# A change to a kernel

A Trainium2 kernel in Tile for eight cores. Each change is traced through the code before it is run; then its result is given, and at the end why.

## The inputs

From the reference program:

~~~python
kernel_name = 'mk_adaln_ffn_d1_seqx_r4_022e07'
_drawn_inputs = setup_float32
def setup_float32(seed: int=0):
    np.random.seed(seed)
    _w = jnp.asarray
    def _rec_inputs():
        import jax
        import jax.numpy as jnp
        _rk = jax.random.key(0)
        x = -8.015e-05 + 0.9999 * jax.random.normal(jax.random.fold_in(_rk, 1), (16, 256, 512), jnp.float32)
        _lenS = 256 - jax.random.randint(jax.random.fold_in(_rk, 7), (16,), 0, max(1, 256 // 4) + 1, jnp.int32)
        _lenS2 = 256 - jax.random.randint(jax.random.fold_in(_rk, 8), (16,), 0, max(1, 256 // 4) + 1, jnp.int32)
        cond_1024 = 0.00191187 + 0.999416 * jax.random.normal(jax.random.fold_in(_rk, 11), (16, 256), jnp.float32)
        return (x, cond_1024)
    x, cond_1024 = _rec_inputs()
    def _L0_cond_setup():
        import jax, jax.numpy as jnp
        import numpy as np
        B, N, V_DIM, Q_DIM = (64, 100, 512, 256)
        key = jax.random.key(0)
        k1, k2, k3, k4 = jax.random.split(key, 4)
        v = jax.random.normal(k1, (B, N, V_DIM), dtype=jnp.float32)
        q = jax.random.normal(k2, (B, Q_DIM), dtype=jnp.float32)
        W3 = jax.random.normal(k3, (Q_DIM, V_DIM), dtype=jnp.float32) * (1.0 / np.sqrt(Q_DIM))
        b3 = jnp.zeros((V_DIM,), dtype=jnp.float32)
        W2 = jax.random.normal(k4, (V_DIM, V_DIM), dtype=jnp.float32) * (1.0 / np.sqrt(V_DIM))
        b2 = jnp.zeros((V_DIM,), dtype=jnp.float32)
        return {'v': v, 'q': q, 'W3': W3, 'b3': b3, 'W2': W2, 'b2': b2}
    _L0_cond_all = _L0_cond_setup()
    _L0_cond_in = {k: v for k, v in _L0_cond_all.items() if k in ('W3', 'b3', 'W2', 'b2')}
    del _L0_cond_all
    def _L0_ffn_setup():
        import jax, jax.numpy as jnp
        import numpy as np
        def ternary_quantize(t, threshold, scale):
            return jnp.where(t > threshold, scale, jnp.where(t < -threshold, -scale, 0.0)).astype(t.dtype)
        key = jax.random.key(0)
        k1, k2, k3 = jax.random.split(key, 3)
        B, S, D = (4, 1024, 512)
        x = jax.random.normal(k1, (B, S, D), dtype=jnp.float32)
        weight = jax.random.normal(k2, (D, D), dtype=jnp.float32) * 0.02
        rram_variation = jax.random.normal(k3, (D, D), dtype=jnp.float32) * 0.05
        return {'x': x, 'weight': weight, 'rram_variation': rram_variation}
    _L0_ffn_all = _L0_ffn_setup()
    _L0_ffn_in = {k: v for k, v in _L0_ffn_all.items() if k in ('weight', 'rram_variation')}
    del _L0_ffn_all
    return {'x': x, 'cond_1024': cond_1024, 'L0_cond_W3': _L0_cond_in['W3'], 'L0_cond_b3': _L0_cond_in['b3'], 'L0_cond_W2': _L0_cond_in['W2'], 'L0_cond_b2': _L0_cond_in['b2'], 'L0_ffn_weight': _L0_ffn_in['weight'], 'L0_ffn_rram_variation': _L0_ffn_in['rram_variation']}
def setup_float32(seed=0):
    import zlib
    import numpy as np
    out = dict(_drawn_inputs(seed))
    spreads = {'L0_cond_b3': (0.0, 0.1), 'L0_cond_b2': (0.0, 2.0)}
    factors = {}
    for name, (base, spread) in spreads.items():
        noise = np.random.default_rng([zlib.crc32(name.encode()), seed]).standard_normal(out[name].shape)
        drawn = base * np.exp(spread * noise) if base else spread * noise
        out[name] = jnp.asarray(drawn.astype(out[name].dtype))
    for name, factor in factors.items():
        out[name] = (out[name] * factor).astype(out[name].dtype)
    return out
def setup_inputs():
    return {k: jnp.asarray(v).astype(jnp.bfloat16) for k, v in setup_float32(0).items()}
~~~

## The kernel

This version passes the check below.

~~~python
from concourse import bass, mybir
from concourse.libnrt import (
    PhysicalAddress,
    get_dma_mask_from_physical,
    logical_to_physical_core_id,
)
from concourse.masks import make_identity
BF = mybir.dt.bfloat16
F32 = mybir.dt.float32
F16 = mybir.dt.float16
ALU = mybir.AluOpType
ACT = mybir.ActivationFunctionType
ENG = mybir.EngineType
ARMS = 128
TH_W, SC_W = 0.2, 0.6
N_WARM = 5
K_ORDER = ((1, 2, 3, 0), (0, 1, 2, 3))
T0, T1, T2, T3 = (0, 0), (0, 1), (1, 0), (1, 1)
WRITES = (
    (T0, (0, 1, 1)), (T0, (1, 2, 1)), (T0, (2, 3, 1)), (T0, (4, 5, 1)), (T0, (5, 7, 1)), (T1, (0, 1, 1)),
    (T0, (3, 8, 4)), (T1, (1, 2, 1)), (T1, (2, 5, 2)), (T1, (5, 7, 1)), (T2, (0, 1, 1)), (T1, (3, 8, 4)),
    (T2, (1, 2, 1)), (T2, (2, 5, 2)), (T2, (5, 7, 1)), (T3, (0, 2, 1)), (T2, (3, 8, 4)), (T3, (4, 6, 1)),
    (T3, (2, 7, 4)), (T3, (3, 8, 4)),
)
HALVED = (1, 2, 4)
REMOTE = [w for w in WRITES if w[1] != (0, 1, 1)]
def input_shard_spec():
    chip = ("core_a", "core_b", "hbm")
    quad = ("core_b", "hbm")
    return {
        "x": (chip, None, None),
        "cond_1024": ("core_a", None),
        "L0_cond_W3": (None, quad),
        "L0_cond_b3": (quad,),
        "L0_ffn_weight": (quad, None),
        "L0_ffn_rram_variation": (quad, None),
    }
def _peers(arm):
    r = arm.logical % 8
    first = arm.logical - r
    phys = [
        logical_to_physical_core_id(first + k, arm.node_id_4, trn_type="TRN2")
        for k in range(8)
    ]
    return r, phys
def _send(cc, arm, copies):
    transfers = []
    share = 16 // len(copies)
    for n, (src, dsts) in enumerate(copies):
        mask = ((1 << share) - 1) << (share * n)
        targets = []
        for phys, ap, sem in dsts:
            mask &= get_dma_mask_from_physical(arm.pa.phys, phys)
            pa = PhysicalAddress.from_phys(phys)
            targets.append(bass.Dst(ap, rid=pa.rid, pnc=pa.pnc, write_sem=sem.sem))
        transfers.append(
            bass.RemoteDMATransfer(
                dma_engine_mask=mask, srcs=[bass.Src(src)], dsts=targets, alu_op=bass.HOSTGEN_ALU_COPY
            )
        )
    cc.remote_dma_fused(transfers)
def _sem_index(rank, tile):
    return next(n for n, (t, rs) in enumerate(REMOTE) if t == tile and rank in range(*rs))
def kernel(tc, ins, outs):
    with tc.manual_schedule(engines={ENG.PE, ENG.DVE, ENG.Activation, ENG.SP, ENG.Pool}):
        _kernel(tc, ins, outs[0])
def _kernel(tc, ins, out):
    nc = tc.nc
    out_v = out[:, :, :].rearrange("(r b) (p j) f -> b p r j f", r=8, j=2)
    with (
        tc.sbuf_pool(name="sb", bufs=1) as sb,
        tc.psum_pool(name="psx", bufs=2) as psx,
        tc.psum_pool(name="psh", bufs=4) as psh,
        tc.psum_pool(name="psy", bufs=2) as psy,
    ):
        wT = [sb.tile([128, 4, 2, 128], BF, name=f"wT{h}") for h in range(2)]
        recv = [sb.tile([128, 8, 2, 512], BF, name=f"recv{b}") for b in range(2)]
        qe = sb.tile([128, 4, 2], F32, name="qe")
        ld = _loads(nc, sb, ins)
        with tc.collective(
            replica_groups=[list(range(8))],
            shared_outs=[t[:] for t in wT + recv + [qe]],
            sems=5 + len(REMOTE),
        ) as cc:
            _body(tc, nc, cc, sb, psx, psh, psy, wT, recv, qe, ld, out_v)
def _loads(nc, sb, ins):
    x, cond = ins["x"], ins["cond_1024"]
    W3, b3 = ins["L0_cond_W3"], ins["L0_cond_b3"]
    W2, b2 = ins["L0_cond_W2"], ins["L0_cond_b2"]
    w_sb = sb.tile([128, 512], BF, name="w_sb")
    r_sb = sb.tile([128, 512], BF, name="r_sb")
    cond_sb = sb.tile([8, 256], BF, name="cond_sb")
    b3_sb = sb.tile([1, 128], BF, name="b3_sb")
    b2_sb = sb.tile([4, 128], BF, name="b2_sb")
    W3_sb = sb.tile([128, 2, 128], BF, name="W3_sb")
    x_sb = [[sb.tile([128, 512], BF, name=f"x_sb{b}_{j}") for j in range(2)] for b in range(2)]
    W2_sb = [sb.tile([128, 512], BF, name=f"W2_sb{k}") for k in range(4)]
    x_v = [x[b].rearrange("(p j) f -> j p f", j=2) for b in range(2)]
    nc.sync.dma_start(out=w_sb[:], in_=ins["L0_ffn_weight"][:, :])
    nc.scalar.dma_start(out=r_sb[:], in_=ins["L0_ffn_rram_variation"][:, :])
    nc.sync.dma_start(out=W3_sb[:], in_=W3[:, :].rearrange("(p k) d -> p k d", k=2))
    for j in range(2):
        nc.sync.dma_start(out=x_sb[0][j][:], in_=x_v[0][j])
    for k in K_ORDER[0][:3]:
        nc.sync.dma_start(out=W2_sb[k][:], in_=W2[k * 128 : (k + 1) * 128, :])
    nc.sync.dma_start(out=b2_sb[:], in_=b2[:].rearrange("(c p) -> c p", p=128))
    zero = sb.tile([128, 512], BF, name="zero")
    nc.vector.memset(zero[:], 0.0)
    nc.gpsimd.dma_start(out=cond_sb[:], in_=cond[:, :])
    nc.gpsimd.dma_start(out=b3_sb[:], in_=b3[:].unsqueeze(0))
    ident = sb.tile([128, 128], BF, name="ident")
    make_identity(nc, ident[:])
    return w_sb, r_sb, cond_sb, b3_sb, b2_sb, W3_sb, x_sb, W2_sb, ident, zero, x_v[1], W2
def _body(tc, nc, cc, sb, psx, psh, psy, wT, recv, qe, ld, out_v):
    w_sb, r_sb, cond_sb, b3_sb, b2_sb, W3_sb, x_sb, W2_sb, ident, zero, x_v1, W2 = ld
    qsem, wsem, csem, osem = cc.sems[0], cc.sems[1:3], cc.sems[3:5], cc.sems[5:]
    osb = [recv[b][:, 0, :, :] for b in range(2)]
    avg = sb.tile([128, 1], BF, name="avg")
    nc.vector.memset(avg[:], 1.0 / 256.0)
    id_w = sb.tile([128, 128], F16, name="id_w")
    id_r = sb.tile([128, 128], BF, name="id_r")
    nc.vector.tensor_scalar(id_w[:], ident[:], 0.5 * SC_W, None, ALU.mult)
    nc.vector.tensor_scalar(id_r[:], ident[:], 0.5, None, ALU.mult)
    warm = sb.tile([128, 1], F32, name="warm")
    nc.scalar.activation(warm[:], avg[:], ACT.Identity)
    pz = psh.tile([128, 512], F32, name="pz", tag="ph")
    def keep_warm(cols):
        nc.tensor.matmul(pz[:, :cols], lhsT=zero[:, :128], rhs=zero[:, :cols], start=True, stop=True)
    for _ in range(N_WARM):
        keep_warm(512)
    for _ in range(2):
        keep_warm(128)
    mine = [sb.tile([128, 2, 128], BF, name=f"mine{h}") for h in range(2)]
    tern = [sb.tile([128, 256], F16, name=f"tern{h}") for h in range(2)]
    pw = [psh.tile([128, 2, 128], F32, name=f"pw{h}", tag="ph") for h in range(2)]
    pos = [sb.tile([128, 256], F16, name=f"pos{h}") for h in range(2)]
    neg = [sb.tile([128, 256], F16, name=f"neg{h}") for h in range(2)]
    half = [w_sb[:, h * 256 : (h + 1) * 256] for h in range(2)]
    nc.vector.tensor_scalar(pos[0][:], half[0], TH_W, None, ALU.is_gt)
    nc.vector.tensor_scalar(neg[0][:], half[0], -TH_W, None, ALU.is_lt)
    nc.vector.tensor_scalar(pos[1][:], half[1], TH_W, None, ALU.is_gt)
    nc.vector.tensor_tensor(tern[0][:], pos[0][:], neg[0][:], ALU.subtract)
    nc.vector.tensor_scalar(neg[1][:], half[1], -TH_W, None, ALU.is_lt)
    def prep_ternary(h):
        for i in range(2):
            nc.tensor.matmul(
                pw[h][:, i, :], lhsT=tern[h][:, i * 128 : (i + 1) * 128], rhs=id_w[:], start=(i == 0), stop=False,
                skip_group_check=True,
            )
    def prep_rram(h):
        for i in range(2):
            nc.tensor.matmul(
                pw[h][:, i, :], lhsT=r_sb[:, (2 * h + i) * 128 : (2 * h + i + 1) * 128], rhs=id_r[:],
                start=False, stop=True, skip_group_check=True,
            )
        nc.scalar.copy(mine[h][:], pw[h][:])
    pc = psy.tile([128, 16], BF, name="pc", tag="y")
    cond_v = cond_sb[:].rearrange("b (p k) -> b k p", k=2)
    for k in range(2):
        nc.tensor.transpose(pc[:, 8 * k : 8 * k + 8], cond_v[:, k, :], ident[:8, :8])
    condT = sb.tile([128, 2, 8], BF, name="condT")
    nc.vector.tensor_copy(condT[:], pc[:].rearrange("p (k b) -> p k b", k=2))
    k = K_ORDER[0][3]
    nc.vector.memset(W2_sb[k][:, 0:1], 0.0)
    nc.sync.dma_start(out=W2_sb[k][:], in_=W2[k * 128 : (k + 1) * 128, :])
    pb3 = psy.tile([128, 1], BF, name="pb3", tag="y")
    nc.tensor.transpose(pb3[:], b3_sb[:], ident[:1, :1])
    b3T = sb.tile([128, 1], F32, name="b3T")
    nc.vector.tensor_copy(b3T[:], pb3[:])
    nc.vector.tensor_tensor(tern[1][:], pos[1][:], neg[1][:], ALU.subtract)
    prep_ternary(0)
    pq = psy.tile([128, 8], F32, name="pq", tag="y")
    for k in range(2):
        nc.tensor.matmul(pq[:], lhsT=W3_sb[:, k, :], rhs=condT[:, k, :], start=(k == 0), stop=(k == 1))
    qmine = sb.tile([128, 8], F32, name="qmine")
    prep_rram(0)
    nc.vector.tensor_scalar(qmine[:], pq[:], b3T[:], 0.0, ALU.add, ALU.max)
    nc.vector.memset(x_sb[1][0][:, 0:1], 0.0)
    nc.sync.dma_start(out=x_sb[1][0][:], in_=x_v1[0])
    def transpose_x(b, dst, j, cs):
        for c in cs:
            nc.tensor.transpose(dst[:, c, :], x_sb[b][j][:, c * 128 : (c + 1) * 128], ident[:])
    def sum_x(b):
        pm = psy.tile([128, 4], F32, name=f"pm{b}", tag="y")
        for c in range(4):
            for j in range(2):
                nc.tensor.matmul(
                    pm[:, c : c + 1], lhsT=x_sb[b][j][:, c * 128 : (c + 1) * 128],
                    rhs=avg[:], start=(j == 0), stop=(j == 1),
                )
        mean = sb.tile([128, 4], F32, name=f"mean{b}")
        nc.vector.tensor_copy(mean[:], pm[:])
        return mean
    def px_tiles():
        return [psx.tile([128, 4, 128], BF, name=f"px{j}", tag="px") for j in range(2)]
    px = [px_tiles()]
    transpose_x(0, px[0][0], 0, (1, 2, 3))
    mean = [sum_x(0)]
    prep_ternary(1)
    prep_rram(1)
    for arm in tc.SwitchCoreId([ENG.Pool], n=ARMS):
        r, phys = _peers(arm)
        q = r % 4
        quad = phys[r - q : r - q + 4]
        _send(cc, arm, [(qmine[:, 2 * i : 2 * i + 2], [(quad[i], qe[:, q, :], qsem)]) for i in range(4)])
        for h in range(2):
            dst = wT[h][:, q, :, :]
            near = [(quad[q], dst, wsem[h]), (quad[q ^ 1], dst, wsem[h])]
            far = [(quad[q ^ 2], dst, csem[h])]
            for dsts in ((near, far), (far, near))[h]:
                _send(cc, arm, [(mine[h][:], dsts)])
        for h in range(2):
            got = wT[h][:, q ^ 2, :, :]
            cc.wait_inc(csem[h], 16, acquire=[got])
            _send(cc, arm, [(got, [(quad[q ^ 1], got, wsem[h])])])
    cc.wait_inc(qsem, 16, acquire=[qe[:]])
    for h in range(2):
        cc.wait_inc(wsem[h], 48, acquire=[wT[h][:]])
    xsT = [
        [[sb.tile([128, 128], F16, name=f"xsT{b}_{c}_{j}") for j in range(2)] for c in range(4)]
        for b in range(2)
    ]
    hq = [[sb.tile([128, 2, 128], BF, name=f"hq{t}_{g}") for g in range(2)] for t in range(4)]
    th = sb.tile([128, 4], F32, name="th")
    def scale_x(b):
        px_0 = psh.tile([128, 1, 128], BF, name="px_0", tag="ph") if b == 0 else px[b][0]
        transpose_x(b, px_0, 0, (0,))
        transpose_x(b, px[b][1], 1, range(4))
        mq = sb.tile([128, 4], F32, name=f"mq{b}")
        nc.vector.tensor_tensor(mq[:], mean[b][:], qe[:, :, b], ALU.mult)
        for c in K_ORDER[0]:
            nc.vector.tensor_scalar(
                xsT[b][c][0][:], (px[b][0] if c else px_0)[:, c, :], mean[b][:, c : c + 1], qe[:, c, b : b + 1], ALU.add, ALU.mult
            )
        for c in K_ORDER[1]:
            nc.scalar.activation(
                xsT[b][c][1][:], px[b][1][:, c, :], ACT.Identity, bias=mq[:, c : c + 1], scale=qe[:, c, b : b + 1]
            )
            if (b, c) == (0, 0):
                nc.scalar.copy(x_sb[1][1][:, 0:1], zero[:, 0:1])
                nc.sync.dma_start(out=x_sb[1][1][:], in_=x_v1[1])
    ph = {}
    def gemm1(t, ks, by_k):
        b, j = divmod(t, 2)
        order = K_ORDER[t % 2]
        if 0 in ks:
            ph[t] = [psh.tile([128, 2, 128], F32, name="ph") for _ in range(2)]
        ks = [order[n] for n in ks]
        def mm(o, k):
            nc.tensor.matmul(
                ph[t][o // 2][:, o % 2, :], lhsT=W2_sb[k][:, o * 128 : (o + 1) * 128], rhs=xsT[b][k][j][:],
                start=(k == order[0] and (o % 2 == 0 or not by_k)), stop=(k == order[-1]),
                skip_group_check=True,
            )
        for k, o in [(k, o) for k in ks for o in range(4)] if by_k else [(k, o) for o in range(4) for k in ks]:
            mm(o, k)
    def quantize(t):
        for g in range(2):
            nc.vector.tensor_tensor(
                hq[t][g][:], ph[t][g][:],
                th[:, 2 * g : 2 * g + 2].unsqueeze(2).to_broadcast([128, 2, 128]), ALU.is_gt,
            )
    py = {}
    def gemm2_begin(t, on_act):
        b, j = divmod(t, 2)
        pool, tag = (psx, "px") if t == 3 else (psy, "y")
        py[t] = [pool.tile([128, 256], F32, name="py", tag=tag) for g in range(2)]
        for g in on_act:
            nc.tensor.matmul(
                py[t][g][:], lhsT=ident[:], rhs=x_sb[b][j][:, g * 256 : (g + 1) * 256], start=True, stop=False
            )
    def gemm2(t, on_act, order):
        b, j = divmod(t, 2)
        for g, k in order:
            nc.tensor.matmul(
                py[t][g][:].rearrange("p (a b) -> p a b", a=2), lhsT=hq[t][k // 2][:, k % 2, :],
                rhs=wT[k // 2][:, 2 * g : 2 * g + 2, k % 2, :],
                start=(k == 0 and g not in on_act), stop=(k == 3),
            )
            if k < 3:
                continue
            cols = slice(g * 256, (g + 1) * 256)
            if g in on_act:
                nc.scalar.copy(osb[b][:, j, cols], py[t][g][:])
            else:
                nc.vector.tensor_tensor(osb[b][:, j, cols], py[t][g][:], x_sb[b][j][:, cols], ALU.add)
    by_half = [[(g, k) for g in range(2) for k in (2 * h, 2 * h + 1)] for h in range(2)]
    by_col = [(g, k) for g in range(2) for k in range(4)]
    scale_x(0)
    gemm1(0, (0, 1), True)
    pb = psy.tile([128, 4], BF, name="pb", tag="y")
    nc.tensor.transpose(pb[:], b2_sb[:], ident[:4, :4])
    nc.vector.tensor_scalar(th[:], pb[:], -1.0 / 256.0, 0.33 / 256.0, ALU.mult, ALU.add)
    gemm1(0, (2, 3), True)
    quantize(0)
    gemm2_begin(0, (0,))
    gemm1(1, range(2), True)
    gemm2(0, (0,), by_half[0])
    gemm2(0, (0,), by_half[1])
    gemm1(1, range(2, 4), True)
    quantize(1)
    px.append(px_tiles())
    transpose_x(1, px[1][0], 0, (1, 2, 3))
    mean.append(sum_x(1))
    scale_x(1)
    for t in (1, None, 2, 3):
        if t is None:
            for u in (2, 3):
                gemm1(u, range(4), False)
                quantize(u)
            continue
        gemm2_begin(t, (1,))
        gemm2(t, (1,), by_col)
    for arm in tc.SwitchCoreId([ENG.Pool, ENG.SP], n=ARMS):
        r, phys = _peers(arm)
        if r:
            for t in range(4):
                b, j = divmod(t, 2)
                sem = osem[_sem_index(r, (b, j))]
                for cols in (slice(0, 256), slice(256, 512)) if t == 0 and r in HALVED else (slice(0, 512),):
                    _send(cc, arm, [(osb[b][:, j, cols], [(phys[0], recv[b][:, r, j, cols], sem)])])
            continue
        for (b, j), ranks in WRITES:
            senders = [s for s in range(*ranks) if s]
            if senders:
                inc = sum(get_dma_mask_from_physical(phys[s], phys[0]).bit_count() for s in senders)
                halves = 2 if (b, j) == T0 and ranks[0] in HALVED else 1
                got = recv[b][:, slice(senders[0], *ranks[1:]), j, :]
                cc.wait_inc(osem[REMOTE.index(((b, j), ranks))], inc * halves, acquire=[got])
            nc.sync.dma_start(out=out_v[b, :, slice(*ranks), j, :], in_=recv[b][:, slice(*ranks), j, :])
~~~

## The check

Each version is built for the chip and then run in the instruction-level simulator with its race detector on. The run must end, and the outputs must be finite and agree with the reference within bounds. A version can fail by a data race, a semaphore race, a deadlock, NaN or inf, wrong values, a read of memory that it has not written, or a refusal by the build. The simulator fills memory that was never written with NaN and refuses most reads of bytes that still belong to an earlier tile. Tile gives a tile its slot at its first write; tiles of one tag take their slots in the order in which the code first writes them, while other ready work may be reordered; a deadlock over slots is found when the kernel is built.

## Change 1, to the kernel above

~~~diff
--- before.py
+++ after.py
@@ -103,11 +103,11 @@
         nc.sync.dma_start(out=x_sb[0][j][:], in_=x_v[0][j])
     for k in K_ORDER[0][:3]:
         nc.sync.dma_start(out=W2_sb[k][:], in_=W2[k * 128 : (k + 1) * 128, :])
-    nc.sync.dma_start(out=b2_sb[:], in_=b2[:].rearrange("(c p) -> c p", p=128))
     zero = sb.tile([128, 512], BF, name="zero")
     nc.vector.memset(zero[:], 0.0)
     nc.gpsimd.dma_start(out=cond_sb[:], in_=cond[:, :])
     nc.gpsimd.dma_start(out=b3_sb[:], in_=b3[:].unsqueeze(0))
+    nc.gpsimd.dma_start(out=b2_sb[:], in_=b2[:].rearrange("(c p) -> c p", p=128))
     ident = sb.tile([128, 128], BF, name="ident")
     make_identity(nc, ident[:])
     return w_sb, r_sb, cond_sb, b3_sb, b2_sb, W3_sb, x_sb, W2_sb, ident, zero, x_v[1], W2
@@ -144,16 +144,16 @@
     def prep_ternary(h):
         for i in range(2):
             nc.tensor.matmul(
-                pw[h][:, i, :], lhsT=tern[h][:, i * 128 : (i + 1) * 128], rhs=id_w[:], start=(i == 0), stop=False,
+                pw[h][:, i, :], lhsT=tern[h][:, i * 128 : (i + 1) * 128], rhs=id_w[:], start=False, stop=True,
                 skip_group_check=True,
             )
+        nc.scalar.copy(mine[h][:], pw[h][:])
     def prep_rram(h):
         for i in range(2):
             nc.tensor.matmul(
                 pw[h][:, i, :], lhsT=r_sb[:, (2 * h + i) * 128 : (2 * h + i + 1) * 128], rhs=id_r[:],
-                start=False, stop=True, skip_group_check=True,
-            )
-        nc.scalar.copy(mine[h][:], pw[h][:])
+                start=(i == 0), stop=False, skip_group_check=True,
+            )
     pc = psy.tile([128, 16], BF, name="pc", tag="y")
     cond_v = cond_sb[:].rearrange("b (p k) -> b k p", k=2)
     for k in range(2):
@@ -168,15 +168,15 @@
     b3T = sb.tile([128, 1], F32, name="b3T")
     nc.vector.tensor_copy(b3T[:], pb3[:])
     nc.vector.tensor_tensor(tern[1][:], pos[1][:], neg[1][:], ALU.subtract)
+    prep_rram(0)
     prep_ternary(0)
     pq = psy.tile([128, 8], F32, name="pq", tag="y")
     for k in range(2):
         nc.tensor.matmul(pq[:], lhsT=W3_sb[:, k, :], rhs=condT[:, k, :], start=(k == 0), stop=(k == 1))
     qmine = sb.tile([128, 8], F32, name="qmine")
-    prep_rram(0)
     nc.vector.tensor_scalar(qmine[:], pq[:], b3T[:], 0.0, ALU.add, ALU.max)
-    nc.vector.memset(x_sb[1][0][:, 0:1], 0.0)
-    nc.sync.dma_start(out=x_sb[1][0][:], in_=x_v1[0])
+    prep_rram(1)
+    prep_ternary(1)
     def transpose_x(b, dst, j, cs):
         for c in cs:
             nc.tensor.transpose(dst[:, c, :], x_sb[b][j][:, c * 128 : (c + 1) * 128], ident[:])
@@ -194,10 +194,16 @@
     def px_tiles():
         return [psx.tile([128, 4, 128], BF, name=f"px{j}", tag="px") for j in range(2)]
     px = [px_tiles()]
-    transpose_x(0, px[0][0], 0, (1, 2, 3))
+    transpose_x(0, px[0][0], 0, (1,))
     mean = [sum_x(0)]
-    prep_ternary(1)
-    prep_rram(1)
+    pb = psy.tile([128, 4], BF, name="pb", tag="y")
+    nc.tensor.transpose(pb[:], b2_sb[:], ident[:4, :4])
+    th = sb.tile([128, 4], F32, name="th")
+    nc.vector.tensor_scalar(th[:], pb[:], -1.0 / 256.0, 0.33 / 256.0, ALU.mult, ALU.add)
+    transpose_x(0, px[0][0], 0, (2, 3))
+    px_0 = psh.tile([128, 1, 128], BF, name="px_0", tag="ph")
+    transpose_x(0, px_0, 0, (0,))
+    transpose_x(0, px[0][1], 1, range(4))
     for arm in tc.SwitchCoreId([ENG.Pool], n=ARMS):
         r, phys = _peers(arm)
         q = r % 4
@@ -221,29 +227,32 @@
         for b in range(2)
     ]
     hq = [[sb.tile([128, 2, 128], BF, name=f"hq{t}_{g}") for g in range(2)] for t in range(4)]
-    th = sb.tile([128, 4], F32, name="th")
     def scale_x(b):
-        px_0 = psh.tile([128, 1, 128], BF, name="px_0", tag="ph") if b == 0 else px[b][0]
-        transpose_x(b, px_0, 0, (0,))
-        transpose_x(b, px[b][1], 1, range(4))
         mq = sb.tile([128, 4], F32, name=f"mq{b}")
-        nc.vector.tensor_tensor(mq[:], mean[b][:], qe[:, :, b], ALU.mult)
-        for c in K_ORDER[0]:
+        on_dve = [(c, 0) for c in K_ORDER[0]]
+        on_act = [(c, 1) for c in K_ORDER[1]]
+        if b == 0:
+            on_act.insert(0, on_dve.pop())
+        for n, (c, j) in enumerate(on_dve):
             nc.vector.tensor_scalar(
-                xsT[b][c][0][:], (px[b][0] if c else px_0)[:, c, :], mean[b][:, c : c + 1], qe[:, c, b : b + 1], ALU.add, ALU.mult
-            )
-        for c in K_ORDER[1]:
+                xsT[b][c][j][:], px[b][j][:, c, :], mean[b][:, c : c + 1], qe[:, c, b : b + 1], ALU.add, ALU.mult
+            )
+            if n == 0:
+                nc.vector.tensor_tensor(mq[:], mean[b][:], qe[:, :, b], ALU.mult)
+            if (b, n) == (0, 1):
+                nc.vector.memset(x_sb[1][0][:, 0:1], 0.0)
+                for i in range(2):
+                    nc.sync.dma_start(out=x_sb[1][i][:], in_=x_v1[i])
+        for c, j in on_act:
+            src = px[b][j][:, c, :] if (b, j) != (0, 0) else px_0[:, c, :]
             nc.scalar.activation(
-                xsT[b][c][1][:], px[b][1][:, c, :], ACT.Identity, bias=mq[:, c : c + 1], scale=qe[:, c, b : b + 1]
-            )
-            if (b, c) == (0, 0):
-                nc.scalar.copy(x_sb[1][1][:, 0:1], zero[:, 0:1])
-                nc.sync.dma_start(out=x_sb[1][1][:], in_=x_v1[1])
+                xsT[b][c][j][:], src, ACT.Identity, bias=mq[:, c : c + 1], scale=qe[:, c, b : b + 1]
+            )
     ph = {}
-    def gemm1(t, ks, by_k):
+    def gemm1(t, ks, by_k, os=range(4)):
         b, j = divmod(t, 2)
         order = K_ORDER[t % 2]
-        if 0 in ks:
+        if 0 in ks and 0 in os:
             ph[t] = [psh.tile([128, 2, 128], F32, name="ph") for _ in range(2)]
         ks = [order[n] for n in ks]
         def mm(o, k):
@@ -252,13 +261,14 @@
                 start=(k == order[0] and (o % 2 == 0 or not by_k)), stop=(k == order[-1]),
                 skip_group_check=True,
             )
-        for k, o in [(k, o) for k in ks for o in range(4)] if by_k else [(k, o) for o in range(4) for k in ks]:
+        for k, o in [(k, o) for k in ks for o in os] if by_k else [(k, o) for o in os for k in ks]:
             mm(o, k)
-    def quantize(t):
-        for g in range(2):
+    def quantize(t, gs=(0, 1), width=2):
+        for o in [o for g in gs for o in range(2 * g, 2 * g + 2, width)]:
+            cut = slice(o % 2, o % 2 + width)
             nc.vector.tensor_tensor(
-                hq[t][g][:], ph[t][g][:],
-                th[:, 2 * g : 2 * g + 2].unsqueeze(2).to_broadcast([128, 2, 128]), ALU.is_gt,
+                hq[t][o // 2][:, cut, :], ph[t][o // 2][:, cut, :],
+                th[:, o : o + width].unsqueeze(2).to_broadcast([128, width, 128]), ALU.is_gt,
             )
     py = {}
     def gemm2_begin(t, on_act):
@@ -284,33 +294,34 @@
                 nc.scalar.copy(osb[b][:, j, cols], py[t][g][:])
             else:
                 nc.vector.tensor_tensor(osb[b][:, j, cols], py[t][g][:], x_sb[b][j][:, cols], ALU.add)
-    by_half = [[(g, k) for g in range(2) for k in (2 * h, 2 * h + 1)] for h in range(2)]
+    by_half = [(g, k) for h in range(2) for g in range(2) for k in (2 * h, 2 * h + 1)]
     by_col = [(g, k) for g in range(2) for k in range(4)]
+    by_row = [(g, k) for k in range(4) for g in range(2)]
     scale_x(0)
-    gemm1(0, (0, 1), True)
-    pb = psy.tile([128, 4], BF, name="pb", tag="y")
-    nc.tensor.transpose(pb[:], b2_sb[:], ident[:4, :4])
-    nc.vector.tensor_scalar(th[:], pb[:], -1.0 / 256.0, 0.33 / 256.0, ALU.mult, ALU.add)
-    gemm1(0, (2, 3), True)
-    quantize(0)
-    gemm2_begin(0, (0,))
-    gemm1(1, range(2), True)
-    gemm2(0, (0,), by_half[0])
-    gemm2(0, (0,), by_half[1])
-    gemm1(1, range(2, 4), True)
+    gemm1(0, range(4), True)
+    quantize(0, width=1)
+    gemm2_begin(0, (1,))
+    gemm2(0, (1,), by_row)
+    gemm1(1, range(4), True)
     quantize(1)
     px.append(px_tiles())
     transpose_x(1, px[1][0], 0, (1, 2, 3))
     mean.append(sum_x(1))
+    transpose_x(1, px[1][0], 0, (0,))
+    transpose_x(1, px[1][1], 1, range(4))
     scale_x(1)
-    for t in (1, None, 2, 3):
-        if t is None:
-            for u in (2, 3):
-                gemm1(u, range(4), False)
-                quantize(u)
-            continue
-        gemm2_begin(t, (1,))
-        gemm2(t, (1,), by_col)
+    gemm2_begin(1, (1,))
+    gemm2(1, (1,), by_col)
+    gemm1(2, range(4), False)
+    quantize(2)
+    gemm1(3, range(4), False, (0, 1))
+    quantize(3, (0,))
+    gemm2_begin(2, (1,))
+    gemm2(2, (1,), by_half)
+    gemm1(3, range(4), False, (2, 3))
+    quantize(3, (1,))
+    gemm2_begin(3, (1,))
+    gemm2(3, (1,), by_half)
     for arm in tc.SwitchCoreId([ENG.Pool, ENG.SP], n=ARMS):
         r, phys = _peers(arm)
         if r:
~~~

### Trace

1. Hunks in order.
- `_loads`: the `b2_sb` load moves from the SP queue to the Pool queue.
- `prep_ternary`/`prep_rram`: start and stop flags swap, and the ACT copy to `mine[h]` moves; `pw` is in tag "ph".
- Preparation order: rram then ternary for each half; the early `x_sb[1][0]` memset and load go away.
- `pb` and `th` move before the first switch; `px_0` (tag "ph") and the `px[0][1]` transposes move there too.
- `scale_x`: ACT takes block (0,0) of b=0, `mq` comes after the first DVE block, and both `x_sb[1]` loads sit behind one memset.
- `gemm1` gains `os`; `quantize` gains `gs` and `width`.
- The tail changes the order of the GEMMs, `on_act` for t=0, and the orders `by_row` and `by_half`.

2. `b2_sb` on Pool: a plain [4,128] BF load into BF with no cast and no transpose. The Trainium skill's DMA page allows plain copies from GpSimd. The only reader is `nc.tensor.transpose(pb[:], b2_sb[:], ident[:4, :4])`, traced later, so it takes a wait on that load. `ident` is made on Pool behind the DMA issue, and nothing the DMA needs comes from PE or DVE. No cycle.

3. `pw[0]` flags. Does the second column block lose its sum? rram i=0 has start=True: the bank's bits clear and columns 0..127 are written. rram i=1 has start=False: bits of columns 128..255 are clear, so it overwrites. ternary i=0 and i=1 have start=False: bits set, so both add. This is the rule of the Trainium skill's PSUM page. No other matmul writes this bank between them, since `prep_ternary(0)` follows directly. Then `nc.scalar.copy(mine[h][:], pw[h][:])` reads after the ternary pair. For h=1 the calls are `prep_rram(1)`, `prep_ternary(1)`, and `tern[1]` is written on DVE before them. All operands are those of the earlier pairs. Sum complete.

4. Tag "ph", four banks. First writes: `pz`, `pw0`, `pw1`, `px_0`; then `ph[0]` takes two (behind `pz` and the copy to `mine[0]`), `ph[1]` two (behind the copy to `mine[1]` and the ACT read of `px_0`), `ph[2]` two (behind `quantize(0)`), `ph[3]` two (behind `quantize(1)`). PE reaches `ph[1]` in `gemm1(1, range(4), True)` after `gemm1(0)`. The ACT read of `px_0` needs `transpose_x(0, px_0, 0, (0,))`, `mq` and `qe`, none of which depends on `gemm1(1)`. No cycle.

5. Tag "y", two banks: `pc`, `pb3`, `pq`, `pm0`, `pb`, `py[0][1]`, `py[0][0]`, `pm1`, `py[1][1]`, `py[1][0]`, `py[2][1]`, `py[2][0]`. Readers on DVE: `condT`, `b3T`, `qmine`, `mean0`, `th`, in the same order as the PE writes. `pb` needs `pq` released: `qmine` precedes `mean` on DVE, and needs only `pq` and `b3T`. `py[1][0]` needs the copy of `pm1`, which precedes `scale_x(1)` on DVE. `py[0]` is drained by the ACT copy and the DVE add before either engine's work for b=1. Closed.

6. Tag "px": `px[0][0]`, `px[0][1]`, `px[1][0]`, `px[1][1]`, `py[3][1]`, `py[3][0]`. `px[1][0]` waits for the DVE blocks c=1,2,3; `px[1][1]` for ACT's four. Both are issued in `scale_x(0)`, ahead of anything that needs `px[1]`. `py[3]` waits for `scale_x(1)` reads only.

7. Is any unwritten block read? For b=0 `on_dve` starts as (1,0),(2,0),(3,0),(0,0); `pop()` removes (0,0). DVE reads `px[0][0]` c=1,2,3, written by `(1,)` and `(2, 3)`. ACT order is (0,0),(0,1),(1,1),(2,1),(3,1). For (0,0), `src` is `px_0[:, 0, :]`, written. For b=1 DVE reads c=1,2,3,0; `transpose_x(1, px[1][0], 0, (0,))` supplies c=0, ahead of `scale_x(1)`. Every `xsT` block is written once.

8. Values of (0,0): ACT gives qe*x + mq with mq = mean*qe, equal to DVE's (x+mean)*qe apart from rounding. `mq` is traced at n=0 on DVE, ahead of the ACT loop, so its read has a producer.

9. The `x_sb[1]` loads: at (b,n)=(0,1) a DVE memset touches one column of `x_sb[1][0]`, and its DMA follows as a tracked overwrite. `x_sb[1][1]` has no earlier access, since the removed ACT copy was its only other writer. First readers are `transpose_x(1, ...)` and `sum_x(1)`, traced later. The DVE memset waits for `qe`; `qe` needs every core's `qmine`, which needs nothing from `x_sb[1]`. No circular wait among cores.

10. The first switch: sends need `qmine`, `mine[0]` and `mine[1]`. PE work newly ahead of it depends on `x_sb[0]`, `b2_sb` and `ident`, all local. Semaphores and counts are untouched.

11. `quantize(0, width=1)`: o=0..3 gives cuts 0:1, 1:2, 0:1, 1:2, tiles 0,0,1,1, and `th[:, o:o+1]` broadcast to [128,1,128]; all shapes agree. Could DVE read a half bank while PE writes the other? All 16 matmuls are traced first, and Tile serializes two engines on one bank of a tensor, so o=0 waits for o=1's last matmul too.

12. `gemm1(3, range(4), False, (0, 1))` allocates `ph[3]`; `(2, 3)` fails `0 in os` and reuses it. With by_k False each o starts its own group; o=1's clear follows o=0's last k, so no open sum is lost. `ph[3][1]` is another bank from the one `quantize(3, (0,))` reads. `hq[3][1]` is written by `quantize(3, (1,))` before `gemm2(3)`.

13. `gemm2`: `by_row` is (0,0),(1,0),(0,1)...(1,3); `by_half` is (0,0),(0,1),(1,0),(1,1),(0,2)...(1,3). Each g sees k=0..3 in order. g=1 is seeded through `ident` with start=True and then k=0 start=False; g=0 starts at k=0. They are separate tiles, hence separate banks, so the interleaved open groups do not clear each other. g=0 adds x on DVE, g=1 has it from the seed.

14. Output: `osb[b][:, j, cols]` for all four t is written before the last switch; halves for ranks 1, 2 and 4 are 0:256 by DVE and 256:512 by ACT, each awaited by its send. The increments still count two sends there.

15. Weighing: no fault was met. The riskiest new access is ACT's read of `px_0` with `mq`, closed by `transpose_x(0, px_0, 0, (0,))` and the DVE write of `mq` traced ahead of it; next is the swapped `pw` accumulation, closed by `start=(i == 0)` in `prep_rram`. The forecast is a pass, with residual doubt about the scheduling of the moved work.

Verdict before the run: it passes the check (chance of passing: 88 in 100).

### Result

The version passed the check.

## Why change 1 passed

A near version read memory that it had not written, or went out of bounds:

~~~text
concourse.bass_interp.WorkerFailure: Worker process crashed during simulation: 1 (exit code 1), 2 (exit code 1), 3 (exit code 1), 4 (exit code 1), 5 (exit code 1), 6 (exit code 1), 7 (exit code 1), 8 (exit code 1)
Worker 1 raised RuntimeError: Attempt to read data for psum tensor px1_207 (id: 8) accessed memory that's uninitialized
(The other workers' errors are in this exception's `raised`, and on stderr.)
~~~

From that version to this one:

~~~diff
--- before.py
+++ after.py
@@ -204,5 +204,5 @@
     px_0 = psh.tile([128, 1, 128], BF, name="px_0", tag="ph")
     transpose_x(0, px_0, 0, (0,))
-    transpose_x(0, px[0][1], 1, (0, 1))
+    transpose_x(0, px[0][1], 1, range(4))
     for arm in tc.SwitchCoreId([ENG.Pool], n=ARMS):
         r, phys = _peers(arm)
@@ -301,5 +301,4 @@
     gemm1(0, range(4), True)
     quantize(0, width=1)
-    transpose_x(0, px[0][1], 1, (2, 3))
     gemm2_begin(0, (1,))
     gemm2(0, (1,), by_row)
~~~

The place most easily broken is the PSUM tile `px[0][1]`. In `scale_x(0)`, ACT now reads all of its blocks: `on_act = [(c, 1) for c in K_ORDER[1]]` gives c = 0, 1, 2, 3, each through `src = px[b][j][:, c, :]`. Those transposes no longer stand inside `scale_x`; the change moved them ahead of the first switch as `transpose_x(0, px[0][1], 1, range(4))`, so all four blocks have a PE write traced before any ACT read.

The near version wrote only `(0, 1)` there and traced `(2, 3)` after `quantize(0, width=1)`, hence after `scale_x(0)`. Tile takes dependencies from the code's order: a read traced before its write gets no wait on it, and the later write waits for the read instead. The message names `px1_207`, which fits the j=1 tile named by `name=f"px{j}"`; the blocks are likely c = 2 and 3, since the message names no access pair.

The rule that decides the case, that a tracked read gets no wait on a write traced after it, comes from how Tile orders the code; the message shows that the bytes were unwritten.

The other moved block is closed too: `transpose_x(0, px_0, 0, (0,))` precedes ACT's read of `px_0`, and for b=1 both tiles are filled before `scale_x(1)`.

On a chip. No chip run of this version is shown, and a pass in the simulator leaves that open.

The trace in hindsight. The forecast was right. Step 7 decided it: it ran the popped list and matched the reads of `px[0][0]` and `px_0` with their writers. It listed ACT's reads (0,1) to (3,1) but did not name their writer, `transpose_x(0, px[0][1], 1, range(4))`, the very line the near version breaks; step 15 named `px_0` as riskiest instead.

Step 9 is false in one clause: "`qe` needs every core's `qmine`". The first switch sends `qmine` only to `quad[i]`, so `qe` needs the `qmine` of the four cores of its own quad; the finding of no circular wait stands. The other steps hold.

The pass settles, in the simulator, the doubt about the scheduling of the moved work and the swapped `pw` flags.

To carry over. When transposes that fill a PSUM tile are moved out of the function that reads it, list every block the readers index and find a write of each traced before the first read.
